# A change to a kernel

A Trainium2 kernel in raw Bass. Each change is traced through the code before it is run; then its result is given, and at the end why.

## The inputs

From the reference program:

~~~python
kernel_name = 'mk_prb_d1_jaxref_r8_4c99b2'
~~~

The reference program's inputs, by name, type and shape:

~~~text
L0_attn_x: float32 [8, 512, 128]
L0_attn_ln_w: float32 [128]
L0_attn_ln_b: float32 [128]
L0_attn_uv_w: float32 [640, 128]
L0_attn_uv_b: float32 [640]
L0_attn_gamma: float32 [2, 128]
L0_attn_beta: float32 [2, 128]
L0_attn_w: float32 [127]
L0_attn_o_w: float32 [128, 256]
L0_attn_o_b: float32 [128]
L0_ffn_W_router: float32 [128, 8]
L0_ffn_W_up: float32 [8, 128, 512]
L0_ffn_W_down: float32 [8, 512, 128]
L0_ffn_W_sh_up: float32 [128, 512]
L0_ffn_W_sh_down: float32 [512, 128]
~~~

## The kernel

This version passes the check below. Parts that the changes do not touch are left out, as marked.

~~~python
from contextlib import ExitStack
import numpy as np
import concourse.bass as bass
from concourse import mybir
from concourse.bass import ds
F32 = mybir.dt.float32
F32R = mybir.dt.float32r
I32 = mybir.dt.int32
ALU = mybir.AluOpType
ACT = mybir.ActivationFunctionType
AX = mybir.AxisListType
P = 128
B, T, D = 8, 512, 128
NT = B * T // P
TB = T // P
EU = 256
S = 128
HALF = S // 2
NE, H, TOPK = 8, 512, 2
# ... lines 20 to 23 left out
SLOT_TILES = TOPK * NT + NE
X0, ROW_W = 2, D + 4
SENT_W = D + 2
FIRST = 4
# ... lines 28 to 31 left out
UVC = 768
BASE, BSW = 512, 640
C_ID, C_LT, C_REV, C_ORDER, C_ROW = 0, 128, 256, 384, 392
C_COS = C_ROW + SLOT_TILES
C_SIN = C_COS + T
C_W = C_SIN + T
# ... lines 38 to 50 left out
def build(nc, x, ln_w, ln_b, uv_w, uv_b, gamma, beta, w, o_w, o_b,
# ... lines 52 to 56 left out
    by_distance = nc.dram_tensor("by_distance", (1, 2 * T), F32).ap()
    slots_in_v = slots_in.rearrange("(s p) d -> p s d", p=P)
    results_v = results[1:SPARE].rearrange("(k n p) d -> p k n d", k=TOPK, p=P)
    with ExitStack() as ctx:
# ... lines 61 to 64 left out
        def sem(name):
            return ctx.enter_context(nc.semaphore(name))
        uvw_hi, uvw_lo = sb("uvw_hi", [P, UVC], F32R), sb("uvw_lo", [P, UVC], F32R)
        ow = sb("ow", [P, 2 * D])
# ... lines 69 to 72 left out
        x_all = sb("x_all", [P, NT, D])
# ... lines 74 to 80 left out
        cos_sin = sb("cos_sin", [P, 2, T])
        base_qk = sb("base_qk", [P, 2, 2, T])
        bias_t = sb("bias_t", [P, BIAS_W])
        cst = sb("cst", [P, C_COS])
        ident, below = cst[:, C_ID:C_ID + P], cst[:, C_LT:C_LT + P]
# ... lines 86 to 88 left out
        N_ROWS = NT * ROW_W
# ... lines 90 to 95 left out
        xs1 = cut(0, (NT, ROW_W))
# ... lines 97 to 100 left out
        stage = cut(N_ROWS + 6656, (2, H))
        early = wdn[:, :, :, :].rearrange("p e c d -> p (e c d)")
        def early_cut(at, shape):
            n = int(np.prod(shape))
            names = "abcd"[:len(shape)]
            return early[:, at:at + n].rearrange(f"p ({' '.join(names)}) -> p {' '.join(names)}", **dict(zip(names, shape)))
        others, first, second, chosen, prod, place = [early_cut(k * NT * NE, (NT, NE)) for k in range(6)]
        best = early_cut(1536, (TOPK, NT))
        after = early_cut(1600, (SLOT_TILES, NE))
        sums = early_cut(2176, (2, 16 + NT, NE))
# ... lines 111 to 119 stand in the diff
        slot_x = sb("slot_x", [P, 2, 2, ROW_W])
        row_sum, spare_row = sb("row_sum", [P, 8, 2]), sb("spare_row", [P, 2])
        dest = sb("dest", [P, 8], I32)
        mean_s, mean_d, var_s = sb("mean_s", [P, NT]), sb("mean_d", [P, NT]), sb("var_s", [P, NT])
        neg_mean, minus_half = sb("neg_mean", [P, NT]), sb("minus_half", [P, 2, NT])
        inv, per_var = sb("inv", [P, 2, NT]), sb("per_var", [P, NT])
        inv1, inv2 = inv[:, 0], inv[:, 1]
        lnw_c, lnb_c, ob_c = sb("lnw_c", [P, 1]), sb("lnb_c", [P, 1]), sb("ob_c", [P, 1])
        uvb_c, uvbias = sb("uvb_c", [P, 4]), sb("uvbias", [P, 4])
        vb_bc = sb("vb_bc", [P, EU])
        gam, gam_sw = sb("gam", [P, 2]), sb("gam_sw", [P, 2])
        bet, bet_sw = sb("bet", [P, 2]), sb("bet_sw", [P, 2])
        wr = sb("wr", [P, NE])
        probs = sb("probs", [P, NT, NE])
        denom = sb("denom", [P, NT])
        weight = sb("weight", [P, TOPK, NT])
        slot_f = sb("slot_f", [P, TOPK, NT])
        slot_i = sb("slot_i", [P, TOPK, NT], I32)
        tiles_i = sb("tiles_i", [P, NE], I32)
        tiles_n = sb("tiles_n", [P, NE], I32)
        ends = sb("ends", [P, 2, 4 + NE])
        starts = sb("starts", [P, NE])
        owner_f = sb("owner_f", [P, SLOT_TILES])
# ... lines 143 to 149 stand in the diff
        zeros_set = sem("zeros_set")
# ... lines 151 to 157 stand in the diff
        stat_chain, route_chain = sem("stat_chain"), sem("route_chain")
        rx_copied, logits_made, probs_made = (
            sem("rx_copied"), sem("logits_made"), sem("probs_made"))
        chosen_made, counted = sem("chosen_made"), sem("counted")
        slots_made, routed = sem("slots_made"), sem("routed")
        xs2_made, xs1_made = sem("xs2_made"), sem("xs1_made")
        ring_ready = sem("ring_ready")
        x2_hi_made, x2_lo_made, x1_hi_made, x1_lo_made = sem("x2_hi_made"), sem("x2_lo_made"), sem("x1_hi_made"), sem("x1_lo_made")
        silu_b_made, ut_made, v_biased, v_made = sem("silu_b_made"), sem("ut_made"), sem("v_biased"), sem("v_made")
        base_made, rot1_made, rot2_made, qk_made, qk_hi_made, qk_lo_made = (
            sem("base_made"), sem("rot1_made"), sem("rot2_made"), sem("qk_made"), sem("qk_hi_made"), sem("qk_lo_made"))
        kern_biased, kern_made, av_done = sem("kern_biased"), sem("kern_made"), sem("av_done")
        g_made = sem("g_made")
        sh_relu, sh_made, shdn_done = sem("sh_relu"), sem("sh_made"), sem("shdn_done")
        ld_shdn = sem("ld_shdn")
        out_acc, out_t_made, rows_added, mixed = (
# ... lines 174 to 176 left out
        returned = [sem(f"returned{i}") for i in range(4)]
        sx_turned, sx_hi_made, sx_lo_made, up_done, relu_done, hid_turned, hid_t_made, dn_done, y_made = (
            sem("sx_turned"), sem("sx_hi_made"), sem("sx_lo_made"), sem("up_done"), sem("relu_done"),
            sem("hid_turned"), sem("hid_t_made"), sem("dn_done"), sem("y_made"))
        sending = sem("sending")
        fetched = [sem(f"fetched{i}") for i in range(B)]
        half_sum, sum_made, stored = sem("half_sum"), sem("sum_made"), sem("stored")
        block = ctx.enter_context(nc.Block())
        def part_of(half, r):
            chunks = "p (c d) -> p c d"
            hi = half == "hi"
            if r == 0:
                return (shup_hi if hi else shup_lo)[:, :].rearrange(chunks, c=HC)
            return (wup_hi if hi else wup_lo)[:, r - 1, :].rearrange(chunks, c=HC)
        def staged(r):
# ... lines 192 to 209 stand in the diff
        AT = {slot: n for n, slot in enumerate(RING)}
        def ring(name, b):
            return banks[AT[name, b] % 4]
        def ready(name, b):
            return AT[name, b] + 1
        P_AV, P_OUT, P_ROUTE = banks[4:6], banks[6], banks[7]
        P_SX, P_UP, P_HT, P_Y = (banks[0], banks[7]), banks[1:3], banks[3:5], banks[5:7]
        LAG_UP, LAG_HT, LAG_DN, LAG_BACK = 1, 3, 4, 5
        STEPS = SLOT_TILES + LAG_BACK
        UNROLL = 8
# ... lines 220 to 234 left out
        def expert_steps(eng, step, load=None):
            def several(turn, first, last=STEPS):
                at = Tile(turn, first)
# ... lines 238 to 244 left out
        def fetch(eng, b, k):
            eng.dma_start(picked[:, b, k], results_v[:, k, b * TB:(b + 1) * TB, :]).then_inc(fetched[b], 16)
        @block.sync
        def _(sp):
            def load_rows(c, a, z):
                sp.dma_start(x_all[:, a:z, :], x_v[:, a:z, :]).then_inc(ld[f"x{c}"], 16)
            sp.dma_start(w_sb[:, :], w.rearrange("(a n) -> a n", a=1)).then_inc(ld["w"], 16)
            load_rows(0, 0, FIRST)
            load_rows(1, FIRST, 12)
            for dst, dst_sw, src in ((gam, gam_sw, gamma), (bet, bet_sw, beta)):
# ... lines 255 to 271 stand in the diff
                    sp.wait_ge(w_lo_made, r - 1)
                sp.dma_start(stage[:, r % 2, :], w_up[r - 1]).then_inc(ld_w[r], 16)
            load_up(1)
            load_up(2)
            sp.wait_ge(zeros_set, 1)
            sp.dma_start(slots_in_v, zeros[:, :].unsqueeze(1).broadcast_to([P, SLOT_TILES, ROW_W])).then_inc(zero_filled, 16)
            for r in range(3, ROUNDS):
                load_up(r)
            sp.wait_ge(routed, 1)
            for e in range(0, NE, 2):
                sp.dma_start(wdn[:, e:e + 2], w_down[e:e + 2].rearrange("e (c p) d -> p e c d", p=P)).then_inc(ld_wdn, 16)
            sp.wait_ge(tokens_sent, 16 * TOPK * NT)
# ... lines 284 to 288 left out
            with sp.Fori(0, n_pairs - 1) as i:
                for h in range(2):
                    sp.wait_ge(sx_turned, i * 4 + (2 * h + 2))
                    sp.wait_ge(dest_made, i * 4 + (2 * h + 2))
                    load_group(ds(i * 4 + (2 * h + 4), 2), h)
            for r in range(4):
                sp.wait_ge(returned[r], 16 * n_pairs)
            for b in range(B):
                fetch(sp, b, 0)
            for b in range(B):
                sp.wait_ge(sum_made, b + 1)
                sp.dma_start(out_v[:, b * TB:(b + 1) * TB, :], x_all[:, b * TB:(b + 1) * TB, :]).then_inc(stored, 16)
            sp.wait_ge(stored, B * 16)
        @block.scalar
        def _(act):
            for s in (base_made, out_t_made, sh_relu, sh_made, silu_b_made, ut_made, v_made):
                act.sem_inc(s, START)
# ... lines 306 to 331 stand in the diff
                act.copy(ow[:, :], banks[5][:, 0:2 * D]).then_inc(ow_made, 1)
            def score_bias_kept():
                act.wait_ge(bias_turned, 2)
                for n in range(2):
                    act.copy(bias_t[:, n * (BIAS_W // 2):(n + 1) * (BIAS_W // 2)], banks[4 + n][:, 0:BIAS_W // 2]).then_inc(bias_kept, 1)
            def weights_hi(r):
                act.wait_ge(ld_w[r], 16)
                act.copy(part_of("hi", r), staged(r)).then_inc(w_hi_made, 1)
            def routing_copied(g):
                act.wait_ge(ring_ready, ready("rt", g))
                if g >= 2:
                    act.wait_ge(logits_made, g - 1)
                act.copy(route_xt[g % 2].rearrange("p t d -> p (t d)"), ring("rt", g)[:, :]).then_inc(rx_copied, 1)
# ... lines 345 to 351 left out
            def second_rows_hi(b):
                act.copy(x2_hi[:, :], of_ring("x2", b)).then_inc(x2_hi_made, 1)
# ... lines 354 to 366 left out
            def v_silu(b):
                for n in range(2):
                    act.wait_ge(v_biased, START + b * 2 + (n + 1))
                    act.wait_ge(av_done, START + b * TB)
                    part = vf[:, 2 * n:2 * n + 2, :].rearrange("p t e -> p (t e)")
                    act.activation(v[:, 2 * n:2 * n + 2, :].rearrange("p t e -> p (t e)"), part, ACT.Silu).then_inc(v_made, 1)
            def u_silu(b):
                act.wait_ge(g_made, START + b * 2)
                for n in range(2):
                    act.activation(ut[:, n, :], of_ring(f"u{n}", b), ACT.Silu, bias=uvbias[:, n:n + 1])\
                       .then_inc(ut_made, 1)
            def shared_relu(b, c):
                product = of_ring(f"sh{c}", b)
                act.wait_ge(shdn_done, START + b * HC + (c - 1) if c >= 2 else START + b * HC)
                act.activation(sh[:, c % 2, :], product, ACT.Relu).then_inc(sh_relu, 1)
            def shared_square(b, c):
                act.wait_ge(sh_relu, START + b * HC + (c + 1))
                act.activation(sh[:, c % 2, :], sh[:, c % 2, :], ACT.Square).then_inc(sh_made, 1)
            def output_out(b):
                act.wait_ge(out_acc, START + b + 1)
                if b >= 1:
# ... lines 388 to 402 stand in the diff
                    routing_copied(4)
                if not first:
# ... lines 405 to 448 stand in the diff
            output_out(B - 1)
            act.wait_ge(mixed, START + B)
            act.wait_ge(w_lo_made, ROUNDS)
            def step(s, j, _):
                if s.exists():
# ... lines 454 to 456 left out
                    act.copy(x1_hi[:, j % 2 * P:j % 2 * P + P], P_SX[j % 2][:, 0:P]).then_inc(sx_hi_made, 1)
# ... lines 458 to 475 left out
        def _(dve):
# ... lines 477 to 487 left out
            def statistics(c, a, z):
                dve.wait_ge(ld[f"x{c}"], 16)
                for k in range(a, z):
                    count[stat_chain.name] = count.get(stat_chain.name, 0) + 1
                    dve.bn_stats(st[:, k, :], x_all[:, k, :]).then_inc(stat_chain, 1)
            def variances(tiles):
                dve.wait_ge(stat_chain, count[stat_chain.name])
                mean, apart, var = mean_s[:, tiles], mean_d[:, tiles], var_s[:, tiles]
                dve.tensor_tensor(mean, st[:, tiles, 1], st[:, tiles, 4], ALU.add)
                dve.tensor_tensor(apart, st[:, tiles, 1], st[:, tiles, 4], ALU.subtract)
                link(stat_chain, dve.tensor_tensor(var, st[:, tiles, 2], st[:, tiles, 5], ALU.add))
                dve.tensor_scalar(neg_mean[:, tiles], mean, -0.5, None, ALU.mult)
                dve.tensor_scalar(var, var, 1.0 / D, None, ALU.mult)
                link(stat_chain, dve.tensor_tensor(apart, apart, apart, ALU.mult))
                link(stat_chain, dve.scalar_tensor_tensor(var, apart, 0.25, var, ALU.mult, ALU.add))
                link(stat_chain, dve.tensor_scalar(inv1[:, tiles], var, EPS, None, ALU.add))
                link(stat_chain, dve.reciprocal(per_var[:, tiles], inv1[:, tiles]))
                link(stat_chain, dve.tensor_tensor(inv2[:, tiles], var, per_var[:, tiles], ALU.mult))
                dve.tensor_scalar(inv2[:, tiles], inv2[:, tiles], EPS, None, ALU.add).then_inc(var_made, 1)
# ... lines 507 to 512 stand in the diff
                last.then_inc(xs1_made, 1)
            def second_norm(b, first=False):
# ... lines 515 to 520 stand in the diff
                last.then_inc(xs2_made, 1)
            def second_rows_lo(b):
                dve.wait_ge(x2_hi_made, b + 1)
                dve.tensor_tensor(x2_lo[:, :], ring("x2", b)[:, :], x2_hi[:, :].bitcast(F32), ALU.subtract).then_inc(x2_lo_made, 1)
            def first_rows_lo(b):
                dve.wait_ge(x1_hi_made, b + 1)
                dve.tensor_tensor(x1_lo[:, :], ring("x1", b)[:, :], x1_hi[:, :].bitcast(F32), ALU.subtract).then_inc(x1_lo_made, 1)
# ... lines 528 to 595 left out
            def rotate_sum(b):
                dve.wait_ge(rot1_made, b + 1)
                dve.wait_ge(rot2_made, START + b + 1)
                dve.tensor_tensor(rot1, rot1, rot2, ALU.add).then_inc(qk_made, 1)
# ... lines 600 to 603 left out
            def v_bias(b):
                dve.wait_ge(v_made, START + b * 2)
                for n in range(2):
                    dve.wait_ge(ring_ready, ready(f"v{n}", b))
                    dve.tensor_tensor(vf[:, 2 * n:2 * n + 2, :], ring(f"v{n}", b)[:, :].rearrange("p (t e) -> p t e", t=2),
                                      vb_bc[:, :].unsqueeze(1).broadcast_to([P, 2, EU]), ALU.add).then_inc(v_biased, 1)
            def kernel_square(b, j):
                dve.wait_ge(ring_ready, ready(f"qk{j}", b))
                if j == 0:
                    dve.wait_ge(av_done, START + b * TB)
                at = (TB - 1 - j) * P
                dve.scalar_tensor_tensor(kern[:, j, :], ring(f"qk{j}", b)[:, :], float(S) ** -0.5,
                                         bias_t[:, at:at + T], ALU.mult, ALU.add).then_inc(kern_biased, 1)
                dve.wait_ge(kern_biased, START + b * TB + (j + 1))
                dve.scalar_tensor_tensor(kern[:, j, :], kern[:, j, :], 0.0, kern[:, j, :],
                                         ALU.max, ALU.mult).then_inc(kern_made, 1)
            def gate(b):
                dve.wait_ge(out_acc, START + b)
                for n in range(2):
                    dve.wait_ge(av_done, START + b * TB + TB)
# ... lines 624 to 648 stand in the diff
                kernel_square(b, 3)
                if route == 0:
# ... lines 651 to 662 stand in the diff
                    mix(b - 1)
                if route == 0:
                    variances(slice(20, NT))
                    first_norm(4)
                if route == 2:
                    routing_second()
# ... lines 669 to 699 stand in the diff
            mix(B - 1)
            dve.wait_ge(w_lo_made, ROUNDS)
            def step(s, j, _):
                if s.exists():
                    dve.wait_ge(sx_hi_made, s.plus(1))
                    at = j % 2 * P
                    dve.tensor_tensor(x1_lo[:, at:at + P], P_SX[j % 2][:, 0:P], x1_hi[:, at:at + P].bitcast(F32),
                                      ALU.subtract).then_inc(sx_lo_made, 1)
# ... lines 708 to 715 left out
                if s.exists() and j % 2 == 1:
# ... lines 717 to 723 left out
                    dve.scalar_tensor_tensor(spare_row[:, :], row_of, 0.0, cst[:, C_ROW:C_ROW + SLOT_TILES][:, ds(s.plus(-1), 2)],
                                             ALU.is_equal, ALU.mult).then_inc(dest_parts, 2)
                    dve.wait_ge(dest_parts, s.plus(1))
                    dve.tensor_tensor(dest[:, pair], row_of, spare_row[:, :], ALU.add).then_inc(dest_made, 2)
            expert_steps(dve, step)
            for b in range(B):
                rows = x_all[:, b * TB:(b + 1) * TB, :]
                dve.wait_ge(fetched[b], TOPK * 16)
                dve.tensor_tensor(rows, rows, picked[:, b, 0], ALU.add).then_inc(half_sum, 1)
                dve.wait_ge(half_sum, b + 1)
                dve.tensor_tensor(rows, rows, picked[:, b, 1], ALU.add).then_inc(sum_made, 1)
        @block.gpsimd
# ... lines 736 to 748 stand in the diff
            pool.wait_ge(ld["w"], 16)
            top = T - (WREL + 1) // 2 + 1
            pool.tensor_copy(dist_row[:, 0:top], w_sb[:, WREL - 1:WREL].broadcast_to([1, top]))
            pool.tensor_copy(dist_row[:, top:top + WREL - 1], turned(WREL - 1))
            pool.tensor_copy(dist_row[:, top + WREL - 1:top + 2 * WREL - 1], turned(WREL))
            low = top + 2 * WREL - 1
            pool.tensor_copy(dist_row[:, low:2 * T], w_sb[:, 0:1].broadcast_to([1, 2 * T - low])).then_inc(dist_made, 1)
            pool.wait_ge(pads_set, 1)
# ... lines 757 to 771 stand in the diff
            for t in range(NT):
                for k in range(TOPK):
                    at = slice(k * 2, k * 2 + SENT_W)
                    pool.indirect_dma_start(slots_in, bass.IndirectOffsetOnAxis(slot_i[:, k, t:t + 1], 0),
                                            xs1[:, t, at], None, element_offset=k * 2).then_inc(tokens_sent, 16)
            def step(s, j, _):
                n, k, at = s.back(LAG_BACK), (j - LAG_BACK) % 4, (j - LAG_BACK) % UNROLL
# ... lines 779 to 785 left out
        def _(pe):
            for s in (shdn_done, av_done, out_acc):
                pe.sem_inc(s, START)
            def product(dst, w_hi, w_lo, m_hi, m_lo, start=True, stop=True):
                pe.matmul(dst, w_hi, m_lo, start=start, stop=False)
# ... lines 791 to 811 stand in the diff
                pe.wait_ge(ow_made, 1)
                for n in range(2):
                    pe.matmul(banks[4 + n][:, 0:BIAS_W // 2], cst[:, C_REV:C_REV + P],
                              bias_t[:, n * (BIAS_W // 2):(n + 1) * (BIAS_W // 2)], start=True, stop=True).then_inc(bias_turned, 1)
            def routing_logits(g):
                pe.wait_ge(rx_copied, g + 1)
                for t in range(TB):
                    n = (g * TB + t) * NE
                    last = pe.matmul(P_ROUTE[:, n:n + NE], route_xt[g % 2][:, t, :], wr[:, :], start=True, stop=True)
                last.then_inc(logits_made, 1)
# ... lines 822 to 838 left out
            def turned(name, b, made, row):
                pe.wait_ge(made, b + 1)
                ring_free(name, b)
                for t in range(TB):
                    last = pe.transpose(ring(name, b)[:, t * P:(t + 1) * P], row(t), ident)
                last.then_inc(ring_ready, 1)
            def uv_part(name, b, at):
                ring_free(name, b)
                product(ring(name, b)[:, :], uvw_hi[:, at:at + P], uvw_lo[:, at:at + P], x2_hi[:, :], x2_lo[:, :])\
                    .then_inc(ring_ready, 1)
            def v_part(b, n):
                ring_free(f"v{n}", b)
                for t in range(2):
                    rows = slice((2 * n + t) * P, (2 * n + t + 1) * P)
                    last = product(ring(f"v{n}", b)[:, t * EU:(t + 1) * EU], x2_hi[:, rows], x2_lo[:, rows],
# ... lines 854 to 867 left out
            def values(b, j):
# ... lines 869 to 872 left out
                for e in range(2):
                    last = pe.matmul(P_AV[e][:, :], v[:, j, e * P:(e + 1) * P], kern[:, j, :], start=(j == 0), stop=(j == TB - 1))
                last.then_inc(av_done, 1)
            def output(b):
                for e in range(2):
                    pe.wait_ge(g_made, START + b * 2 + (e + 1))
                    last = pe.matmul(P_OUT[:, :], ow[:, e * D:(e + 1) * D], g[:, e, :], start=False, stop=(e == 1))
                last.then_inc(out_acc, 1)
            def output_turned(b):
                pe.wait_ge(out_t_made, START + b + 1)
                ring_free("fin", b)
                for t in range(TB):
                    last = pe.transpose(ring("fin", b)[:, t * P:(t + 1) * P], out_t[:, t * P:(t + 1) * P], ident)
                last.then_inc(ring_ready, 1)
            def routing_turned(g):
                turned("rt", g, xs1_made, lambda t: xs1[:, g * TB + t, X0:X0 + D])
            def second_rows_turned(b):
                turned("x2", b, xs2_made, lambda t: xs2[:, t, :])
            def first_rows_turned(b):
                turned("x1", b, xs1_made, lambda t: xs1[:, b * TB + t, X0:X0 + D])
            def base_part(b):
                pe.wait_ge(x2_lo_made, START + b + 1)
                uv_part("base", b, BASE)
                uv_part("bsw", b, BSW)
# ... lines 897 to 910 stand in the diff
                    routing_turned(4)
                if route == 3:
                    routing_counted()
                pe.wait_ge(qk_lo_made, START + b + 1)
                scores(b, 0)
                scores(b, 1)
                if not first:
                    output(b - 1)
                if route == 1:
# ... lines 920 to 972 stand in the diff
            pe.wait_ge(mixed, START + B)
            pe.wait_ge(ld_wdn, 16 * (NE // 2))
            id_regs = [pe.alloc_register(f"expert{k}") for k in range(LAG_DN + UNROLL)]
            def load(s):
                ahead = LAG_DN if s.is_at_least(LAG_DN) else 0
                n = ahead + UNROLL if s.exists() else ahead
                pe.load(id_regs[:n], owner[0:1, ds(s.back(ahead).plus(0), n)])
# ... lines 980 to 983 left out
            def step(s, j, experts):
# ... lines 985 to 992 left out
                if n.exists():
# ... lines 994 to 996 left out
                    for c in range(HC):
                        last = pe.transpose(P_HT[h][:, c * P:(c + 1) * P], hid[:, h, c * P:(c + 1) * P], ident)
                    last.then_inc(hid_turned, 1)
                n, h = s.back(LAG_UP), (j - LAG_UP) % 2
                if n.exists():
# ... lines 1002 to 1004 left out
                    rows = slice(h * P, (h + 1) * P)
# ... lines 1006 to 1009 left out
                if n.exists():
# ... lines 1011 to 1014 left out
                    for c in range(HC):
                        rows = slice(c * P, (c + 1) * P)
                        last = pe.matmul(P_Y[h][:, 0:D], hid_t[:, h, rows], wdn[:, of, c, :].rearrange("p a d -> p (a d)"),
# ... lines 1018 to 1040 left out
~~~

## The check

Each version is built for the chip and then run in the instruction-level simulator with its race detector on. The run must end, and the outputs must be finite and agree with the reference within bounds. A version can fail by a data race, a semaphore race, a deadlock, NaN or inf, wrong values, a read of memory that it has not written, or a refusal by the build. The simulator fills memory that was never written with NaN and refuses most reads of bytes that still belong to an earlier tile.

## Change 1, to the kernel above

~~~diff
--- before.py
+++ after.py
@@ -111,9 +111,10 @@
         route_xt = early_cut(2944, (TB, D)), early_cut(3456, (TB, D))
         dist_row = early[0:1, 0:2 * T]
         st = early_cut(1024, (NT, 6))
-        uv_raw, ow_raw = early_cut(2944, (5, P)), early_cut(2944 + 640, (2, P))
+        uv_raw, ow_raw = early_cut(2944, (6, P)), early_cut(2944 + 768, (2, P))
+        lnb_row, uv_lnb = early_cut(1216, (P,)), early_cut(2176, (4, P))
         spare_g = g[:, :, :].rearrange("p t d -> p (t d)")
-        uvt, lnb_bc = spare_g[:, 0:UVC], spare_g[:, UVC:UVC + P]
+        uvt_v, lnb_bc = spare_g[:, 0:EU], spare_g[:, EU:EU + P]
         hid, hid_t = cut(9344, (2, H)), cut(10368, (2, H))
         slot_y = cut(11392, (4, D))
         picked = cut(0, (B, TOPK, TB, D))
@@ -143,7 +144,7 @@
         owner = sb("owner", [P, SLOT_TILES], I32)
         banks = [bank(f"bank{i}") for i in range(8)]
         ld = {n: sem(f"ld_{n}") for n in
-              ("ident", "cst", "cols", "turn_cols", "wr", "ob", "wide", "cos_sin", "uv", "ow", "x0", "x1", "x2", "x3", "w", "dist", "bias")}
+              ("ident", "cst", "lnw", "lnb", "lnb_c", "cols", "turn_cols", "wr", "ob", "wide", "cos_sin", "uv", "ow", "x0", "x1", "x2", "x3", "w", "dist", "bias")}
         ld_w = [sem(f"ld_w{i}") for i in range(ROUNDS)]
         ld_wdn = sem("ld_wdn")
         zero_filled, tokens_sent = sem("zero_filled"), sem("tokens_sent")
@@ -151,7 +152,7 @@
         pads_set, dist_made, bias_turned = sem("pads_set"), sem("dist_made"), sem("bias_turned")
         bias_kept = sem("bias_kept")
         uv_turned, uv_copied, uv_bias_mm = sem("uv_turned"), sem("uv_copied"), sem("uv_bias_mm")
-        uv_split, uv_kept, lnb_made = sem("uv_split"), sem("uv_kept"), sem("lnb_made")
+        vb_made, lnb_made, uvb_parts, uvb_made = sem("vb_made"), sem("lnb_made"), sem("uvb_parts"), sem("uvb_made")
         uvw_made, ow_turned, ow_made, silu_loaded = sem("uvw_made"), sem("ow_turned"), sem("ow_made"), sem("silu_loaded")
         w_hi_made, w_lo_made = sem("w_hi_made"), sem("w_lo_made")
         var_made, inv_made = sem("var_made"), sem("inv_made")
@@ -192,18 +193,20 @@
             return stage[:, r % 2, :].rearrange("p (c d) -> p c d", c=HC)
         RING = [("x2", 0), ("base", 0), ("bsw", 0), ("x1", 0), ("rt", 0)]
         for b in range(B):
-            RING += [("v0", b), ("v1", b), ("sh0", b), ("sh1", b), ("u0", b), ("u1", b)]
+            up, gates = [("sh0", b), ("sh1", b)], [("u0", b), ("u1", b)]
+            RING += [("v0", b), ("v1", b)] + (up + gates if b > 0 else gates + up)
             RING += [("rt", 4)] if b == 1 else []
             RING += [("qk0", b), ("qk1", b)]
             RING += [("rt", 5)] if b == 1 else []
             RING += [("qk2", b), ("qk3", b)]
-            RING += [("rt", 1)] if b == 0 else [("rt", 6)] if b == 1 else []
             RING += [("sh2", b), ("sh3", b)]
-            RING += [("rt", 7)] if b == 1 else []
+            RING += [("rt", 1)] if b == 0 else []
             RING += [("fin", b - 1)] if b > 0 else []
             if b < B - 1:
-                RING += [("x2", b + 1), ("base", b + 1), ("bsw", b + 1)]
-                RING += [("rt", 2)] if b == 0 else []
+                RING += [("x2", b + 1)]
+                RING += [("rt", 6)] if b == 1 else []
+                RING += [("base", b + 1), ("bsw", b + 1)]
+                RING += [("rt", 2)] if b == 0 else [("rt", 7)] if b == 1 else []
                 RING += [("x1", b + 1)]
                 RING += [("rt", 3)] if b == 0 else []
         RING += [("fin", B - 1)]
@@ -255,17 +258,13 @@
                 for to, of in ((dst[:, :], src), (dst_sw[0:HALF, :], src[:, HALF:S]), (dst_sw[HALF:S, :], src[:, 0:HALF])):
                     sp.dma_start(to, of.rearrange("a s -> s a"), allow_slow_non_contiguous=True).then_inc(ld["turn_cols"], 16)
             sp.dma_start(vb_bc[:, :], uv_b[EU:2 * EU].rearrange("(a e) -> a e", a=1).broadcast_to([P, EU])).then_inc(ld["wide"], 16)
-            sp.dma_start(cos_sin[:, :, :], consts[:, C_COS:C_W].rearrange("p (a t) -> p a t", a=2)).then_inc(ld["cos_sin"], 16)
-            sp.dma_start(cst[:, C_LT:C_COS], consts[:, C_LT:C_COS]).then_inc(ld["cst"], 16)
-            load_rows(2, 12, 20)
-            load_rows(3, 20, NT)
-            sp.dma_start(wr[:, :], w_router, allow_slow_non_contiguous=True).then_inc(ld["wr"], 16)
-            sp.dma_start(stage[:, 0, :], w_sh_up).then_inc(ld_w[0], 16)
-            sp.dma_start(ob_c[:, :], o_b.rearrange("(p a) -> p a", a=1), allow_slow_non_contiguous=True).then_inc(ld["ob"], 16)
-            sp.wait_ge(dist_made, 1)
-            sp.dma_start(by_distance, dist_row[:, :]).then_inc(ld["dist"], 16)
             sp.wait_ge(ld["dist"], 16)
             sp.dma_start(bias_t[:, :], bass.AP(by_distance.tensor, by_distance.offset, [[1, P], [1, BIAS_W]])).then_inc(ld["bias"], 16)
+            sp.dma_start(cos_sin[:, :, :], consts[:, C_COS:C_W].rearrange("p (a t) -> p a t", a=2)).then_inc(ld["cos_sin"], 16)
+            load_rows(2, 12, 20)
+            sp.dma_start(wr[:, :], w_router, allow_slow_non_contiguous=True).then_inc(ld["wr"], 16)
+            load_rows(3, 20, NT)
+            sp.dma_start(ob_c[:, :], o_b.rearrange("(p a) -> p a", a=1), allow_slow_non_contiguous=True).then_inc(ld["ob"], 16)
             sp.dma_start(shdn[:, :, :], w_sh_down.rearrange("(c p) d -> p c d", p=P)).then_inc(ld_shdn, 16)
             def load_up(r):
                 if r >= 2:
@@ -306,26 +305,33 @@
             def cols(dst, src):
                 act.dma_start(dst, src, allow_slow_non_contiguous=True).then_inc(ld["cols"], 16)
             act.dma_start(ident, consts[:, C_ID:C_ID + P]).then_inc(ld["ident"], 16)
-            act.dma_start(uv_raw, uv_w.rearrange("(c p) h -> p c h", p=P)).then_inc(ld["uv"], 16)
+            act.dma_start(uv_raw[:, 0:5, :], uv_w.rearrange("(c p) h -> p c h", p=P)).then_inc(ld["uv"], 16)
+            act.dma_start(uv_raw[0:HALF, 5, :], uv_w[2 * EU + HALF:2 * EU + S]).then_inc(ld["uv"], 16)
+            act.dma_start(uv_raw[HALF:S, 5, :], uv_w[2 * EU:2 * EU + HALF]).then_inc(ld["uv"], 16)
             as_col = "(p a) -> p a"
-            cols(lnw_c[:, :], ln_w.rearrange(as_col, a=1))
-            cols(lnb_c[:, :], ln_b.rearrange(as_col, a=1))
+            act.dma_start(lnw_c[:, :], ln_w.rearrange(as_col, a=1), allow_slow_non_contiguous=True).then_inc(ld["lnw"], 16)
+            act.dma_start(lnb_row, ln_b.rearrange("(a h) -> a h", a=1).broadcast_to([P, D])).then_inc(ld["lnb"], 16)
             cols(uvb_c[:, 0:2], uv_b[0:EU].rearrange("(a p) -> p a", p=P))
             cols(uvb_c[:, 2:3], uv_b[2 * EU:2 * EU + S].rearrange(as_col, a=1))
             cols(uvb_c[0:HALF, 3:4], uv_b[2 * EU + HALF:2 * EU + S].rearrange(as_col, a=1))
             cols(uvb_c[HALF:S, 3:4], uv_b[2 * EU:2 * EU + HALF].rearrange(as_col, a=1))
+            act.wait_ge(dist_made, 1)
+            act.dma_start(by_distance, dist_row[:, :]).then_inc(ld["dist"], 16)
+            act.dma_start(lnb_c[:, :], ln_b.rearrange(as_col, a=1), allow_slow_non_contiguous=True).then_inc(ld["lnb_c"], 16)
             act.dma_start(ow_raw, o_w.rearrange("p (c e) -> p c e", c=2)).then_inc(ld["ow"], 16)
+            act.dma_start(stage[:, 0, :], w_sh_up).then_inc(ld_w[0], 16)
+            act.dma_start(cst[:, C_LT:C_COS], consts[:, C_LT:C_COS]).then_inc(ld["cst"], 16)
             act.wait_ge(zeros_set, 1)
             act.activation(silu_b[:, 0, 0:1], zeros[:, 0:1], ACT.Silu).then_inc(silu_loaded, 1)
             def turned_weights():
                 act.wait_ge(uv_turned, 1)
-                act.wait_ge(ld["cols"], 6 * 16)
-                act.copy(uvt[:, 0:512], banks[4][:, :])
-                act.copy(uvt[:, BASE:BASE + S], banks[5][:, 0:S])
-                act.copy(uvt[:, BSW:BSW + HALF], banks[5][:, HALF:S])
-                act.copy(uvt[:, BSW + HALF:UVC], banks[5][:, 0:HALF]).then_inc(uv_kept, 1)
-                act.wait_ge(uv_kept, 1)
-                act.activation(uvw_hi[:, :], uvt, ACT.Copy, scale=lnw_c[:, :]).then_inc(uv_copied, 1)
+                act.wait_ge(ld["lnw"], 16)
+                act.activation(uvw_hi[:, 0:512], banks[4][:, :], ACT.Copy, scale=lnw_c[:, :]).then_inc(uv_copied, 1)
+                act.activation(uvw_hi[:, 512:UVC], banks[5][:, 0:UVC - 512], ACT.Copy, scale=lnw_c[:, :]).then_inc(uv_copied, 1)
+            def value_weights():
+                act.wait_ge(uvw_made, 1)
+                act.copy(uvt_v, banks[4][:, EU:2 * EU])
+                act.wait_ge(ld["lnb_c"], 16)
                 act.copy(lnb_bc, lnb_c[:, :].broadcast_to([P, P])).then_inc(lnb_made, 1)
             def output_weights():
                 act.wait_ge(ow_turned, 1)
@@ -388,15 +394,20 @@
                     act.wait_ge(ring_ready, ready("fin", b - 1))
                 act.activation(out_t, P_OUT[:, :], ACT.Identity, bias=ob_c[:, :]).then_inc(out_t_made, 1)
             def turn(b, first, last, route):
+                if first:
+                    u_silu(b)
                 act.wait_ge(qk_made, START + b + 1)
                 act.copy(qk_hi[:, :, :].rearrange("p a t -> p (a t)"),
                          rot1.rearrange("p a t -> p (a t)")).then_inc(qk_hi_made, 1)
-                shared_relu(b, 0)
-                shared_relu(b, 1)
-                v_silu(b)
-                u_silu(b)
-                if route == 0:
-                    score_bias_kept()
+                if first:
+                    v_silu(b)
+                    shared_relu(b, 0)
+                    shared_relu(b, 1)
+                else:
+                    shared_relu(b, 0)
+                    shared_relu(b, 1)
+                    v_silu(b)
+                    u_silu(b)
                 shared_square(b, 0)
                 shared_square(b, 1)
                 if route == 1:
@@ -405,44 +416,38 @@
                     output_out(b - 1)
                 if route == 1:
                     routing_copied(5)
-                    weights_hi(2)
+                if route >= 4:
+                    weights_hi(2 * route - 7)
+                    weights_hi(2 * route - 6)
+                shared_relu(b, 2)
+                shared_relu(b, 3)
+                if not last:
+                    second_rows_hi(b + 1)
                 if route == 0:
                     routing_copied(1)
-                if route == 2:
-                    weights_hi(5)
-                if route == 3:
-                    weights_hi(8)
-                shared_relu(b, 2)
-                shared_relu(b, 3)
-                if route == 1:
-                    routing_copied(6)
-                    routing_copied(7)
-                if not last:
-                    second_rows_hi(b + 1)
                 shared_square(b, 2)
                 shared_square(b, 3)
+                if route == 1:
+                    routing_copied(6)
                 if not last:
                     base_silu(b + 1)
                     first_rows_hi(b + 1)
                 if route == 0:
                     routing_copied(2)
                     routing_copied(3)
-                    weights_hi(1)
-                if route == 1:
+                if route == 1:
+                    routing_copied(7)
                     routing_probs()
-                    weights_hi(3)
-                    weights_hi(4)
-                if route == 2:
-                    weights_hi(6)
-                    weights_hi(7)
             turned_weights()
             second_rows_hi(0)
+            value_weights()
             output_weights()
-            weights_hi(0)
-            act.wait_ge(uv_split, 1)
+            act.wait_ge(uvb_made, 1)
             act.wait_ge(ld["turn_cols"], 6 * 16)
             base_silu(0)
             first_rows_hi(0)
+            weights_hi(0)
+            score_bias_kept()
             routing_copied(0)
             act.wait_ge(ld["ob"], 16)
             sequence_turns(act, turn)
@@ -507,6 +512,7 @@
             statistics(0, 0, FIRST)
             variances(slice(0, FIRST))
             def first_norm(b):
+                dve.wait_ge(inv_made, (1, 2, 3, 3, 3, 5, 5, 5)[b])
                 for t in range(b * TB, b * TB + TB):
                     last = dve.tensor_scalar(xs1[:, t, X0:X0 + D], x_all[:, t, :], neg_mean[:, t:t + 1], inv1[:, t:t + 1],
                                              ALU.add, ALU.mult)
@@ -515,6 +521,7 @@
                 if not first:
                     dve.wait_ge(ring_ready, ready("x2", b - 1))
                 dve.wait_ge(xs1_made, b + 1)
+                dve.wait_ge(inv_made, (1, 2, 4, 4, 4, 6, 6, 6)[b])
                 for t in range(TB):
                     n = b * TB + t
                     last = dve.tensor_scalar(xs2[:, t, :], xs1[:, n, X0:X0 + D], inv2[:, n:n + 1], None, ALU.mult)
@@ -624,25 +631,29 @@
                     dve.wait_ge(ut_made, START + b * 2 + (n + 1))
                     dve.tensor_tensor(g[:, n, :], P_AV[n][:, :], ut[:, n, :], ALU.mult).then_inc(g_made, 1)
             def mix(b):
+                rows = x_all[:, b * TB:(b + 1) * TB, :]
+                dve.tensor_tensor(rows, rows, xs1[:, b * TB:(b + 1) * TB, X0:X0 + D], ALU.add).then_inc(rows_added, 1)
                 dve.wait_ge(ring_ready, ready("fin", b))
                 dve.wait_ge(rows_added, b + 1)
-                rows = x_all[:, ds(b * TB, TB), :]
                 dve.tensor_tensor(rows, ring("fin", b)[:, :].rearrange("p (t d) -> p t d", t=TB), rows, ALU.add).then_inc(mixed, 1)
+            def weights_lo(r):
+                dve.wait_ge(w_hi_made, r + 1)
+                dve.tensor_tensor(part_of("lo", r), staged(r), part_of("hi", r).bitcast(F32), ALU.subtract).then_inc(w_lo_made, 1)
             def turn(b, first, last, route):
                 if not first:
                     gate(b - 1)
-                rotate_sum(b)
-                v_bias(b)
+                    rotate_sum(b)
+                    v_bias(b)
                 qk_split(b)
                 if route == 0:
-                    dve.wait_ge(inv_made, 3)
-                    first_norm(1)
+                    variances(slice(FIRST, 20))
                     dve.wait_ge(bias_kept, 2)
                 if route == 1:
-                    first_norm(6)
-                    first_norm(7)
+                    first_norm(5)
                 kernel_square(b, 0)
                 kernel_square(b, 1)
+                if route == 0:
+                    first_norm(1)
                 if not last:
                     second_norm(b + 1)
                 kernel_square(b, 2)
@@ -651,12 +662,17 @@
                     first_norm(2)
                     first_norm(3)
                     statistics(3, 20, NT)
+                if route == 1:
+                    first_norm(6)
+                    first_norm(7)
                 if route == 2:
                     routing_first()
                 if route == 3:
                     routing_counts()
                 if route == 4:
                     routing_owners()
+                if route >= 4:
+                    weights_lo(2 * route - 7)
                 if not last:
                     second_rows_lo(b + 1)
                 if not first:
@@ -669,31 +685,43 @@
                 if route == 3:
                     routing_tiles()
                     routing_slots()
+                if route >= 4:
+                    weights_lo(2 * route - 6)
                 if not last:
                     rotate_base(b + 1)
                     first_rows_lo(b + 1)
-                if route == 0:
-                    dve.wait_ge(inv_made, 5)
-                    first_norm(5)
                 if route == 2:
                     routing_weights()
-            dve.wait_ge(inv_made, 1)
+            dve.wait_ge(ld["uv"], 3 * 16)
+            dve.wait_ge(ld["lnb"], 16)
+            by_lnb = lnb_row.unsqueeze(1).broadcast_to([P, 2, P])
+            dve.tensor_tensor(uv_lnb[:, 0:2, :], uv_raw[:, 0:2, :], by_lnb, ALU.mult).then_inc(uvb_parts, 1)
+            dve.tensor_tensor(uv_lnb[:, 2:4, :], uv_raw[:, 4:6, :], by_lnb, ALU.mult).then_inc(uvb_parts, 1)
+            dve.wait_ge(uvb_parts, 2)
+            dve.tensor_reduce(uvbias[:, :], uv_lnb, AX.X, ALU.add).then_inc(uvb_parts, 1)
             first_norm(0)
             second_norm(0, True)
-            dve.wait_ge(uv_copied, 1)
-            dve.scalar_tensor_tensor(uvw_lo[:, :], uvt, lnw_c[:, :], uvw_hi[:, :].bitcast(F32), ALU.mult, ALU.subtract)\
-               .then_inc(uvw_made, 1)
+            dve.wait_ge(ld["cols"], 4 * 16)
+            dve.wait_ge(uvb_parts, 3)
+            dve.tensor_tensor(uvbias[:, :], uvbias[:, :], uvb_c[:, :], ALU.add).then_inc(uvb_made, 1)
+            dve.wait_ge(uv_copied, 2)
+            dve.scalar_tensor_tensor(uvw_lo[:, 512:UVC], banks[5][:, 0:UVC - 512], lnw_c[:, :], uvw_hi[:, 512:UVC].bitcast(F32),
+                                     ALU.mult, ALU.subtract)
+            dve.scalar_tensor_tensor(uvw_lo[:, 0:512], banks[4][:, :], lnw_c[:, :], uvw_hi[:, 0:512].bitcast(F32),
+                                     ALU.mult, ALU.subtract).then_inc(uvw_made, 1)
             second_rows_lo(0)
+            statistics(1, FIRST, 12)
+            statistics(2, 12, 20)
             dve.wait_ge(uv_bias_mm, 1)
             dve.wait_ge(ld["wide"], 16)
-            dve.tensor_tensor(uvbias[:, :], banks[6][:, 0:4], uvb_c[:, :], ALU.add)
-            dve.tensor_tensor(vb_bc[:, :], banks[6][:, EU:2 * EU], vb_bc[:, :], ALU.add).then_inc(uv_split, 1)
-            statistics(1, FIRST, 12)
-            statistics(2, 12, 20)
+            dve.tensor_tensor(vb_bc[:, :], banks[6][:, 0:EU], vb_bc[:, :], ALU.add).then_inc(vb_made, 1)
+            dve.wait_ge(vb_made, 1)
+            v_bias(0)
             dve.wait_ge(ld["cos_sin"], 16)
             rotate_base(0)
+            rotate_sum(0)
             first_rows_lo(0)
-            variances(slice(FIRST, 20))
+            weights_lo(0)
             dve.wait_ge(ld["cst"], 16)
             sequence_turns(dve, turn)
             gate(B - 1)
@@ -736,13 +764,6 @@
         def _(pool):
             def root(part, tiles):
                 pool.tensor_tensor(inv[:, part, tiles], inv[:, part, tiles], minus_half[:, part, tiles], ALU.pow).then_inc(inv_made, 1)
-            def weights_lo(r):
-                pool.wait_ge(w_hi_made, r + 1)
-                pool.tensor_tensor(part_of("lo", r), staged(r), part_of("hi", r).bitcast(F32), ALU.subtract).then_inc(w_lo_made, 1)
-            def add_rows(b):
-                rows = x_all[:, b * TB:(b + 1) * TB, :]
-                pool.wait_ge(xs1_made, b + 1)
-                pool.tensor_tensor(rows, rows, xs1[:, b * TB:(b + 1) * TB, X0:X0 + D], ALU.add).then_inc(rows_added, 1)
             def turned(n):
                 end = w_sb[0:1, n - 1:n]
                 return bass.AP(end.tensor, end.offset, [list(end.ap[0]), [-1, n]])
@@ -757,15 +778,12 @@
             pool.wait_ge(var_made, 1)
             root(slice(0, 2), slice(0, FIRST))
             pool.wait_ge(var_made, 2)
-            root(0, slice(FIRST, 20))
-            root(1, slice(FIRST, 20))
-            weights_lo(0)
+            root(slice(0, 2), slice(FIRST, 8))
+            root(0, slice(8, 20))
+            root(1, slice(8, 20))
             pool.wait_ge(var_made, 3)
             root(0, slice(20, NT))
             root(1, slice(20, NT))
-            for b in range(B):
-                add_rows(b)
-                weights_lo(b + 1)
             pool.wait_ge(zero_filled, 16)
             pool.wait_ge(slots_made, 1)
             pool.sem_inc(sending, 1)
@@ -791,21 +809,21 @@
                 pe.matmul(dst, w_lo, m_hi, start=False, stop=False)
                 return pe.matmul(dst, w_hi, m_hi, start=False, stop=stop)
             pe.wait_ge(ld["ident"], 16)
-            pe.wait_ge(ld["uv"], 16)
+            pe.wait_ge(ld["uv"], 3 * 16)
             for c in range(4):
                 pe.transpose(banks[4][:, c * P:(c + 1) * P], uv_raw[:, c, :], ident)
-            pe.transpose(banks[5][:, 0:P], uv_raw[:, 4, :], ident).then_inc(uv_turned, 1)
+            for c in range(2):
+                last = pe.transpose(banks[5][:, c * P:(c + 1) * P], uv_raw[:, 4 + c, :], ident)
+            last.then_inc(uv_turned, 1)
             def output_weights():
                 pe.wait_ge(ld["ow"], 16)
-                pe.wait_ge(uv_kept, 1)
+                pe.wait_ge(uvw_made, 1)
                 for c in range(2):
                     last = pe.transpose(banks[5][:, c * P:(c + 1) * P], ow_raw[:, c, :], ident)
                 last.then_inc(ow_turned, 1)
-            def uv_biases():
+            def value_bias():
                 pe.wait_ge(lnb_made, 1)
-                for n, at in enumerate((0, P, BASE, BSW)):
-                    pe.matmul(banks[6][:, n:n + 1], uvt[:, at:at + P], lnb_c[:, :], start=True, stop=True)
-                pe.matmul(banks[6][:, EU:2 * EU], lnb_bc, uvt[:, EU:2 * EU], start=True, stop=True).then_inc(uv_bias_mm, 1)
+                pe.matmul(banks[6][:, 0:EU], lnb_bc, uvt_v, start=True, stop=True).then_inc(uv_bias_mm, 1)
             def score_bias():
                 pe.wait_ge(ld["cst"], 16)
                 pe.wait_ge(ld["bias"], 16)
@@ -897,14 +915,18 @@
             def turn(b, first, last, route):
                 v_part(b, 0)
                 v_part(b, 1)
+                if first:
+                    uv_part("u0", b, 0)
+                    uv_part("u1", b, P)
+                    routing_logits(0)
                 pe.wait_ge(x1_lo_made, START + b + 1)
+                if first:
+                    pe.wait_ge(w_lo_made, 1)
                 shared_up(b, 0)
                 shared_up(b, 1)
-                uv_part("u0", b, 0)
-                uv_part("u1", b, P)
-                if route == 0:
-                    score_bias()
-                    routing_logits(0)
+                if not first:
+                    uv_part("u0", b, 0)
+                    uv_part("u1", b, P)
                 if route == 1:
                     routing_logits(2)
                     routing_logits(3)
@@ -920,53 +942,55 @@
                     routing_turned(5)
                 scores(b, 2)
                 scores(b, 3)
-                if route == 0:
-                    routing_turned(1)
                 if route == 1:
                     routing_logits(4)
-                    routing_turned(6)
                 shared_up(b, 2)
                 shared_up(b, 3)
+                if route == 0:
+                    pe.wait_ge(ld_shdn, 16)
+                    routing_turned(1)
                 if route == 1:
                     routing_logits(5)
-                    routing_turned(7)
                 pe.wait_ge(out_t_made, START + b)
                 shared_down(b, 0)
                 shared_down(b, 1)
-                if route == 0:
-                    routing_logits(1)
                 if not first:
                     output_turned(b - 1)
                 values(b, 0)
                 if not last:
                     second_rows_turned(b + 1)
-                if route == 1:
-                    routing_logits(6)
+                if route == 0:
+                    routing_logits(1)
+                if route == 1:
+                    routing_turned(6)
                 values(b, 1)
-                if route == 1:
-                    routing_logits(7)
                 if not last:
                     base_part(b + 1)
                 if route == 0:
                     routing_turned(2)
+                if route == 1:
+                    routing_turned(7)
                 if not last:
                     first_rows_turned(b + 1)
                 if route == 0:
                     routing_turned(3)
                 values(b, 2)
+                if route == 1:
+                    routing_logits(6)
                 values(b, 3)
+                if route == 1:
+                    routing_logits(7)
                 shared_down(b, 2)
                 shared_down(b, 3)
             second_rows_turned(0)
-            uv_biases()
-            output_weights()
             pe.wait_ge(uvw_made, 1)
             base_part(0)
             first_rows_turned(0)
+            output_weights()
+            value_bias()
             pe.wait_ge(ld["wr"], 16)
+            score_bias()
             routing_turned(0)
-            pe.wait_ge(w_lo_made, 1)
-            pe.wait_ge(ld_shdn, 16)
             sequence_turns(pe, turn)
             output(B - 1)
             output_turned(B - 1)
~~~

### Trace

1. The hunks, in order.
- `early`: `uv_raw` becomes 6 chunks at 2944, `ow_raw` moves to 3712, `lnb_row` is added at 1216 and `uv_lnb` at 2176. `uvt_v` and `lnb_bc` sit in `g`.
- Semaphores: `lnw`, `lnb`, `lnb_c`, `vb_made`, `uvb_parts` and `uvb_made` are added. `uv_split` and `uv_kept` go.
- `RING`: `u` comes before `sh` for b=0, and rt1, rt6 and rt7 move.
- SP: the distance store, the `stage` load and the `cst` load leave.
- ACT: those DMAs arrive, `uvw_hi` is taken from banks 4 and 5, and the turns are reordered.
- DVE: `inv_made` waits by table, `weights_lo` and the row addition arrive, and the start is reordered.
- Pool: the roots are split, and `weights_lo` and `add_rows` go.
- PE: six transposes, `value_bias`, and a new turn order.

2. Early memory. `wdn` gives 8*4*128 = 4096 floats.
- `st` is 1024..1216, `lnb_row` 1216..1344, `uv_lnb` 2176..2688, `uv_raw` 2944..3712 and `ow_raw` 3712..3968. None of these overlap, and `dist_row` ends at 1024.
- `route_xt[0]` is 2944..3456, over `uv_raw`. Can ACT overwrite it while DVE still multiplies `uv_raw`? `routing_copied(0)` follows `act.wait_ge(uvb_made, 1)`, which follows `uvb_parts` 3. PE's reads ended at `uv_turned`.
- `route_xt[1]` covers `ow_raw`. ACT passed `ow_turned` first.
- Both closed.

3. Biases.
- Three `uv` DMAs are waited for in full (48). Four `cols` DMAs match `4 * 16`. `lnb` and `lnw` have their own semaphores.
- Chunk 5 holds rows HALF..S and then 0..HALF, matching `uvb_c` column 3. Chunks 0,1,4,5 give `uvbias` columns 0..3.
- The reduction [P,4,128] to [P,4] waits for `uvb_parts` 2, and the addition waits for 3. Same-engine reads right after writes can be stale with no semaphore between the two, as the Trainium skill's VectorE page says. Here each one has a wait.
- `tensor_reduce(..., AX.X, ALU.add)` uses an argument order that no printed line confirms.

4. Weights.
- ACT writes `uvw_hi` from bank 4 (512 columns) and from bank 5 (256), then DVE waits `uv_copied, 2`. Each DVE operation has one PSUM tensor input, which is legal.
- Is there a bank conflict on bank 4? ACT's `uvt_v` copy waits `uvw_made, 1`. PE's next write of bank 5 waits for the same semaphore. PE's next write of bank 4 is `score_bias`, after `ow_made`, and ACT queued that behind the `uvt_v` copy.
- The skill's PSUM page makes two engines in one bank and quadrant an error, so these waits matter. They hold.

5. Value bias.
- `lnb_bc` as stationary and `uvt_v` as moving give ln_b times rows 256..511 in bank 6, on every partition. That is the former result.
- DVE waits `uv_bias_mm`, then `wide`, then `vb_made`, before `v_bias(0)`.
- `P_OUT` is bank 6. PE first reaches it in `shared_down(0,0)`, after `qk_lo_made`, which DVE gives later than its read of bank 6. `g` is first written by `gate(0)`, after `uv_bias_mm`. Closed.

6. Roots and norms.
- `inv_made` 1 covers tiles 0..3 and 2 covers 4..7, both parts. 3 covers part 0 of 8..19 and 4 covers part 1. 5 and 6 cover 20..31.
- The tables (1,2,3,3,3,5,5,5) and (1,2,4,4,4,6,6,6) agree for each b.
- `first_norm` runs 0,1,2,3,4,5,6,7, so `xs1_made` counts the groups truly. `var_made` 2 comes in turn 0 before `first_norm(1)`, and 3 comes before `first_norm(5)`.

7. Ring against PE order.
- Start: x2, base, bsw, x1, rt0.
- Turn 0: v0,v1,u0,u1,sh0,sh1,qk0..qk3,sh2,sh3,rt1,x2,base,bsw,rt2,x1,rt3.
- Turn 1: v0,v1,sh0,sh1,u0,u1,rt4,qk0,qk1,rt5,qk2,qk3,sh2,sh3,fin0,x2,rt6,base,bsw,rt7,x1.
- Both equal the list. Later turns keep v, sh, u, qk, sh, fin, x2, base, bsw, x1. The body of `ring_free` is left out.

8. Is there a deadlock at the start?
- DVE stops at `v_bias(0)` until v0 (position 5, bank 1) and v1 (6, bank 2). Their banks held base and bsw, which ACT's `base_silu(0)` reads after `uvb_made`, given earlier.
- rt0 takes bank 0, freed by `second_rows_lo(0)`. PE's `value_bias` needs `lnb_made`, which depends on `uvw_made`, a DMA and, ahead of them on ACT, `second_rows_hi(0)`, whose x2 PE turns earlier.
- u0 takes bank 3 and needs `first_rows_lo(0)`, which DVE reaches after v1. `w_lo_made` 1 follows from ACT's `weights_hi(0)`, whose `stage` load ACT issued. Closed.
- On DMAs: SP waits for `dist`, ACT sends it after `dist_made`, and Pool needs only `w`, the first SP load shown.

9. Turn 0.
- u1 is at position 8, bank 0, freed by `routing_copied(0)`. sh0 and sh1 take banks 1 and 2 after `v_bias(0)`.
- qk2 takes bank 1 after `shared_relu(0,0)`, which ACT reaches after `v_silu(0)`.
- rt1 takes bank 1 after `kernel_square(0,2)`. That stands behind `first_norm(1)` and `second_norm(1)`, which need only the roots and x2 of 0.
- `logits(1)` needs `routing_copied(1)`, behind `second_rows_hi(1)`. PE turns x2 before that wait.
- rt3 takes bank 3 after `base_silu(1)`. No cycle.

10. Turn 1.
- sh1 (27, bank 3) needs rt3 copied, which needs `logits_made` 2, given in turn 0. rt4 (30, bank 2) needs `shared_relu(1,0)`, which comes on ACT right after the `qk_hi` copy.
- qk2 (34, bank 2) needs rt4 copied, and `routing_copied(4)` waits for `logits_made` 3, already given.
- rt6 needs `xs1_made` 7, and DVE runs `first_norm(6)` after square 3 without needing rt6. bsw (42, bank 2) needs `mix(0)`, after `second_rows_lo(2)`.
- x1 (44, bank 0) needs rt6 copied, and ACT does that before `base_silu(2)`. rt7's copy waits for logits 6, given by `logits(5)`. No cycle.

11. Rounds.
- Round 0 is early, and `2 * route - 7` and `- 6` give 1,2 / 3,4 / 5,6 / 7,8 for routes 4..7. All 9 come about if `sequence_turns`, left out, passes the turn number.
- `load_up(3)` waits for `w_lo_made` 2, reached in turn 4. `load_up(4)` waits for 3, also turn 4. `load_up(8)` waits for 7, reached in turn 6, and hi(8) is in turn 7.
- SP is held until turn 4, but the zero fill goes out earlier and the `wdn` loads come later. Closed.

12. `mix`.
- Both additions are on DVE with `rows_added` b+1 between them. `first_norm` read those rows earlier on the same queue, and DVE waits for `xs1_made` b+1 in `second_norm(b)`, ahead of `mix(b)`.
- `xs1` is overlaid by `picked`. `mix(7)` precedes all expert steps, and the fetches follow `returned`. `hid_t` overlaps `stage`, and the ACT and DVE waits for `w_lo_made, ROUNDS` are kept. Closed.

13. Weighing. No fault is found in the printed lines. The riskiest new access is the reuse of `uv_raw` as `route_xt[0]` now that DVE reads it too, and `act.wait_ge(uvb_made, 1)` closes it. What remains uncertain is `ring_free`, `sequence_turns` and overlays in left-out lines. A pass is expected.

Verdict before the run: it passes the check (chance of passing: 82 in 100).

### Result

The version passed the check. It also gave the right result on a Trainium2 chip.

## Why change 1 passed

A near version failed with a semaphore race:

~~~text
SemaphoreRace: DVE (I-896) waits for semaphore $104 ld_cols >= 64, which can be met by Activation (I-168) (incremented it to 16), Activation (I-169) (incremented it to 32), Activation (I-170) (incremented it to 48), Activation (I-171) (incremented it to 64) and also by Activation (I-169) (incremented it to 32), Activation (I-170) (incremented it to 48), Activation (I-171) (incremented it to 64), Activation (I-174) (incremented it to 80): on hardware the wait may pass after either.
~~~

From that version to this one:

~~~diff
--- before.py
+++ after.py
@@ -145,5 +145,5 @@
         banks = [bank(f"bank{i}") for i in range(8)]
         ld = {n: sem(f"ld_{n}") for n in
-              ("ident", "cst", "lnw", "lnb", "cols", "turn_cols", "wr", "ob", "wide", "cos_sin", "uv", "ow", "x0", "x1", "x2", "x3", "w", "dist", "bias")}
+              ("ident", "cst", "lnw", "lnb", "lnb_c", "cols", "turn_cols", "wr", "ob", "wide", "cos_sin", "uv", "ow", "x0", "x1", "x2", "x3", "w", "dist", "bias")}
         ld_w = [sem(f"ld_w{i}") for i in range(ROUNDS)]
         ld_wdn = sem("ld_wdn")
@@ -318,5 +318,5 @@
             act.wait_ge(dist_made, 1)
             act.dma_start(by_distance, dist_row[:, :]).then_inc(ld["dist"], 16)
-            cols(lnb_c[:, :], ln_b.rearrange(as_col, a=1))
+            act.dma_start(lnb_c[:, :], ln_b.rearrange(as_col, a=1), allow_slow_non_contiguous=True).then_inc(ld["lnb_c"], 16)
             act.dma_start(ow_raw, o_w.rearrange("p (c e) -> p c e", c=2)).then_inc(ld["ow"], 16)
             act.dma_start(stage[:, 0, :], w_sh_up).then_inc(ld_w[0], 16)
@@ -332,5 +332,5 @@
                 act.wait_ge(uvw_made, 1)
                 act.copy(uvt_v, banks[4][:, EU:2 * EU])
-                act.wait_ge(ld["cols"], 5 * 16)
+                act.wait_ge(ld["lnb_c"], 16)
                 act.copy(lnb_bc, lnb_c[:, :].broadcast_to([P, P])).then_inc(lnb_made, 1)
             def output_weights():
~~~

The easiest place to break was `dve.wait_ge(ld["cols"], 4 * 16)`, ahead of the addition that reads `uvb_c`. Exactly four DMAs fill `uvb_c`, and each adds 16 to `ld["cols"]`, so 64 is that semaphore's final total and means all four have landed.

In the near version the load of `lnb_c` also went through `cols(...)`. That made a fifth increment of 16. The message shows `ld_cols >= 64` met either by I-168 to I-171, or by I-169, I-170, I-171 and I-174. I-174 is likely the `lnb_c` load and the other four the `uvb_c` loads. The wait could then pass with one `uvb_c` load outstanding.

Issuing all five from Activation does not help. The Trainium skill's DMA page says completion is not FIFO per issuing engine, and that a count shared by DMAs in flight does not show which bytes landed. The race rule itself comes from the message.

Here the load increments `ld["lnb_c"]`, and `act.wait_ge(ld["lnb_c"], 16)` guards the copy into `lnb_bc`. The kernel before the change was safe differently: all six column loads shared `ld["cols"]`, but its wait was for the full `6 * 16`. No chip run of the near version is shown. This version was run on a chip and was right.

The trace in hindsight. The forecast was right. Step 3 decided it, with "Four `cols` DMAs match `4 * 16`", but it names only `lnw` and `lnb` as separate. It does not say that the `lnb_c` load, ordered after neither the wait nor the four loads it counts, had to stay off `ld["cols"]`, and step 13 ranks the reuse of `uv_raw` as riskier. Steps 7, 8 and 13 rest partly on left-out code: `ring_free`, the body of `base_silu` and overlays. Step 11 assumes how `sequence_turns` passes `route`. The pass settles that the build takes the `tensor_reduce` argument order and that this schedule does not deadlock.

To carry over. When a change splits waits on DMAs that share a semaphore, check that each wait counts every increment that is ordered neither after the wait nor after the increments it counts. Where a later load needs only its own consumer to wait, look for a semaphore of its own.
